# A change to a kernel

A Trainium2 kernel in Tile for eight cores. Each change is traced through the code before it is run; then its result is given, and at the end why.

## The inputs

From the reference program:

~~~python
kernel_name = 'mk_seq_postln_d1_jaxref_r4_d491ce'
~~~

The reference program's inputs, by name, type and shape, before any split over the cores:

~~~text
L0_attn_x: bfloat16 [2, 2048, 256]
L0_attn_Wq_w: bfloat16 [256, 256]
L0_attn_Wq_b: bfloat16 [256]
L0_attn_Wk_w: bfloat16 [256, 256]
L0_attn_Wk_b: bfloat16 [256]
L0_attn_Wv_w: bfloat16 [256, 256]
L0_attn_Wv_b: bfloat16 [256]
L0_attn_convq_w: bfloat16 [256, 256, 3]
L0_attn_convq_b: bfloat16 [256]
L0_attn_convk_w: bfloat16 [256, 256, 3]
L0_attn_convk_b: bfloat16 [256]
L0_attn_qproj_w: bfloat16 [256, 512]
L0_attn_qproj_b: bfloat16 [256]
L0_attn_kproj_w: bfloat16 [256, 512]
L0_attn_kproj_b: bfloat16 [256]
L0_attn_tau1_w: bfloat16 [512, 1, 3]
L0_attn_tau1_b: bfloat16 [512]
L0_attn_tau2_w: bfloat16 [16, 512, 1]
L0_attn_tau2_b: bfloat16 [16]
L0_attn_del1_w: bfloat16 [512, 1, 3]
L0_attn_del1_b: bfloat16 [512]
L0_attn_del2_w: bfloat16 [16, 512, 1]
L0_attn_del2_b: bfloat16 [16]
L0_attn_out_w: bfloat16 [256, 256]
L0_attn_out_b: bfloat16 [256]
L0_ffn_weight: bfloat16 [256, 256]
L0_ffn_bias: bfloat16 [256]
L0_ffn_delta_w: bfloat16 [256, 8]
L0_ffn_delta_act: bfloat16 [1]
~~~

## The kernel

This version passes the check below. Parts that the changes do not touch are left out, as marked.

~~~python
from concourse import mybir
import concourse.bass as bass
f32 = mybir.dt.float32
bf16 = mybir.dt.bfloat16
i32 = mybir.dt.int32
ACT = mybir.ActivationFunctionType
ALU = mybir.AluOpType
AX = mybir.AxisListType
L, D = 2048, 256
GROUPS = [list(range(8))]
UQ = 256
NU = 16
# ... lines 13 to 23 left out
def kernel(tc, ins, outs):
    nc = tc.nc
    I = {k.replace("L0_attn_", "").replace("L0_ffn_", "f_"): v for k, v in ins.items()}
    out = outs[0]
    x = I["x"]
    pid = nc.partition_id()
    a_ = nc.snap(pid // 4)
    g_ = nc.snap(pid % 4)
    dr = nc.dram_tensor("gates", [8, 32, 512], bf16)
    with tc.tile_pool(name="sb", bufs=1) as sb, tc.tile_pool(
        name="wk", bufs=2
    ) as wk, tc.tile_pool(name="ps", bufs=1, space=bass.MemoryType.PSUM) as ps:
        def psA(shape, dt=f32):
            return ps.tile(shape, dt, name="psA", tag="A", bufs=2)
        def psB(shape, dt=f32):
# ... lines 39 to 54 stand in the diff
        nc.scalar.dma_start(out=P_sb[64:128, :], in_=I["kproj_w"][:, :])
        nc.scalar.dma_start(out=P_sb[0:64, :], in_=I["qproj_w"][:, :])
        for n, e in (("k", nc.sync), ("q", nc.scalar)):
            C_sb[n] = sb.tile([128, 2, 768], bf16, name="C_" + n)
            e.dma_start(
                out=C_sb[n][:], in_=I["conv%s_w" % n].rearrange("(oc p) i j -> p oc (i j)", p=128)
            )
        for n in ("k", "q"):
            W_sb[n] = sb.tile([128, 2, 256], bf16, name="W_" + n)
            nc.sync.dma_start(
                out=W_sb[n][:], in_=I["W%s_w" % n].rearrange("(ic p) c -> p ic c", p=128)
            )
        ident = sb.tile([128, 128], bf16, name="ident")
        zero = sb.tile([128, 512], bf16, name="zero")
        nc.vector.memset(zero[:], 0.0)
        nc.vector.memset(ident[:], 1.0)
        nc.gpsimd.affine_select(
            out=ident[:], in_=ident[:], compare_op=ALU.is_equal, fill=0.0, base=0,
            pattern=[[-1, 128]], channel_multiplier=1,
        )
        b1 = sb.tile([128, 8], bf16, name="b1")
        for k, n in enumerate(("tau1_b", "del1_b")):
            nc.gpsimd.dma_start(
                out=b1[:, 4 * k : 4 * k + 4].rearrange("p (cc par) -> p cc par", cc=2),
                in_=I[n].rearrange("(cc p par) -> p cc par", cc=2, p=128),
            )
        Wt2 = sb.tile([32, 512], bf16, name="Wt2")
        nc.gpsimd.dma_start(out=Wt2[0:16, :], in_=I["tau2_w"].rearrange("h c one -> h (c one)"))
        nc.gpsimd.dma_start(out=Wt2[16:32, :], in_=I["del2_w"].rearrange("h c one -> h (c one)"))
        b2 = sb.tile([32, 1], bf16, name="b2")
        nc.gpsimd.dma_start(out=b2[0:16, :], in_=I["tau2_b"].rearrange("(h one) -> h one", one=1))
        nc.gpsimd.dma_start(out=b2[16:32, :], in_=I["del2_b"].rearrange("(h one) -> h one", one=1))
        bqk = {}
        for n, e in (("k", nc.gpsimd), ("q", nc.sync)):
            t = sb.tile([128, 2, 2], bf16, name="bb_" + n)
            e.dma_start(out=t[:, 0, :], in_=I["W%s_b" % n].rearrange("(ic p) -> p ic", p=128))
            e.dma_start(out=t[:, 1, :], in_=I["conv%s_b" % n].rearrange("(ic p) -> p ic", p=128))
            pb = sb.tile([128, 1], bf16, name="pb_" + n)
            for half in range(2):
                e.dma_start(
                    out=pb[64 * half : 64 * half + 64, :],
                    in_=I["%sproj_b" % n].rearrange("(h one) -> h one", one=1),
                )
            bqk[n] = (t, pb)
        Wv_sb = sb.tile([64, 256], bf16, name="Wv_sb")
        nc.sync.dma_start(out=Wv_sb[:], in_=I["Wv_w"][:, :])
        ow_sb = sb.tile([128, 2, 256], bf16, name="ow_sb")
        fw_sb = sb.tile([128, 2, 256], bf16, name="fw_sb")
        dw_sb = sb.tile([128, 2, 8], bf16, name="dw_sb")
# ... lines 104 to 110 stand in the diff
            nc.sync.dma_start(out=fw_sb[:], in_=I["f_weight"].rearrange("(oc p) c -> p oc c", p=128))
            nc.sync.dma_start(out=dw_sb[:], in_=I["f_delta_w"].rearrange("(oc p) c -> p oc c", p=128))
            nc.sync.dma_start(
                out=da_sb[:], in_=I["f_delta_act"].rearrange("(a b) -> a b", a=1).to_broadcast([128, 1])
            )
            nc.sync.dma_start(
                out=ob_sb[:], in_=I["out_b"].rearrange("(a b) -> a b", a=1).to_broadcast([128, 256])
            )
# ... lines 119 to 125 stand in the diff
                    "one p qb c -> (one p) qb c"
                ),
            )
# ... lines 129 to 136 stand in the diff
            QX = sb.tile([128, 2, 2048], bf16, name="QX")
            KX = sb.tile([128, 2, 2048], bf16, name="KX")
            scl = sb.tile([32, 1], f32, name="scl")
            nc.vector.memset(scl[:], 0.5)
            nc.vector.memset(scl[0:16, :], 0.125)
            W2T = sb.tile([128, 8, 32], bf16, name="W2T")
            nc.vector.memset(W2T[:], 0.0)
            cb = {n: sb.tile([128, 1], f32, name="cb_" + n) for n in "qk"}
            for n in "qk":
                nc.vector.memset(cb[n][:], 0.0)
            for b in (32, 96):
                nc.vector.memset(cb["q"][b : b + 16], 1.0)
                nc.vector.memset(cb["q"][b : b + 1], 0.0)
# ... lines 150 to 159 stand in the diff
                for n in range(4):
                    for cc in range(2):
                        nc.tensor.transpose(
                            pt[:, cc, 128 * n : 128 * n + 128],
                            x_sb[:, 4 * g4 + n, 128 * cc : 128 * cc + 128],
# ... lines 165 to 171 stand in the diff
            xo = sb.tile([128, 2, 514], bf16, name="xo")
            nc.vector.tensor_copy(xo[:], xT[:, :, bass.ds(g_ * 512 + 1, 514)])
            b1f = sb.tile([128, 8], f32, name="b1f")
            nc.vector.tensor_copy(b1f[:], b1[:])
            b2h = sb.tile([32, 1], f32, name="b2h")
# ... lines 177 to 194 stand in the diff
                nc.tensor.transpose(
                    pt[:, i, :], Wt2[:, cc * 256 + par : cc * 256 + 256 : 2], ident[0:32, 0:32]
                )
            nc.vector.tensor_copy(W2T[:, 0:4, 0:16], pt[:, :, 0:16])
            nc.vector.tensor_copy(W2T[:, 4:8, 16:32], pt[:, :, 16:32])
            PT = sb.tile([128, 4, 128], bf16, name="PT")
# ... lines 201 to 207 stand in the diff
                pb_ = psB([128, 2, 3, 64])
                for qk, n in enumerate(("q", "k")):
                    hs = slice(64 * qk, 64 * qk + 64)
                    for j in range(3):
                        for oc in range(2):
                            nc.tensor.matmul(
                                pb_[:, qk, j, :],
                                lhsT=C_sb[n][:, oc, ic * 384 + j : ic * 384 + 384 : 3],
                                rhs=PT[:, 2 + oc, hs],
                                start=(oc == 0), stop=(oc == 1 and j != 1),
                            )
                        if j == 1:
                            nc.tensor.matmul(
                                pb_[:, qk, j, :], lhsT=ident[:], rhs=PT[:, ic, hs], start=False, stop=True
                            )
                nc.vector.tensor_copy(Bh[:, ic], pb_[:])
                nc.vector.tensor_tensor(Bl[:, ic], pb_[:], Bh[:, ic], op=ALU.subtract)
            Ah = sb.tile([128, 2, 2, 3, 64], bf16, name="Ah")
            Al = sb.tile([128, 2, 2, 3, 64], bf16, name="Al")
            def foldA(cc):
                pa_ = psB([128, 2, 192])
                for qk, n in enumerate(("q", "k")):
                    k = 0
                    for ic in range(2):
                        for bt in (Bh, Bl):
                            nc.tensor.matmul(
                                pa_[:, qk, :], lhsT=W_sb[n][:, ic, 128 * cc : 128 * cc + 128],
                                rhs=bt[:, ic, qk].rearrange("p j h -> p (j h)"),
                                start=(k == 0), stop=(k == 3),
                            )
                            k += 1
                nc.vector.tensor_copy(Ah[:, cc].rearrange("p a j h -> p a (j h)"), pa_[:])
                nc.vector.tensor_tensor(
# ... lines 241 to 257 stand in the diff
            nc.vector.tensor_scalar(td[:], tg[:], scl[:], scl[:], op0=ALU.mult, op1=ALU.add)
            with tc.collective(replica_groups=GROUPS, shared_outs=[dr[:]], sems=1) as cc_:
                (recv,) = cc_.sems
                inc = cc_.remote_dma_broadcast_einops(dr[:], td[:], remote_sem=recv, repeat="R p f -> S R p f")
                cc_.wait_inc(recv, inc, acquire=[dr[:]])
            tb = sb.tile([128, 2, 512], bf16, name="tb")
# ... lines 264 to 274 stand in the diff
                    ident[:].rearrange("q (ap hh d) -> q ap hh d", hh=2, d=16),
                )
            btot, bed = {}, {}
            def biases(n):
# ... lines 279 to 298 stand in the diff
                nc.vector.tensor_copy(bc[:, 0:4], pbz[:])
                nc.vector.tensor_copy(bc[:, 4:5], pbias[:])
                tot = sb.tile([128, 1], f32, name="btot_" + n)
                nc.vector.tensor_reduce(tot[:], bc[:], axis=AX.X, op=ALU.add)
                btot[n], bed[n] = tot, bc
# ... lines 304 to 314 stand in the diff
                                t0 = 512 * (2 * pair + half) + j + 1
                                nc.tensor.matmul(
                                    pp[64 * half : 64 * half + 64, :], lhsT=at[:, cc, qk, j, :],
                                    rhs=xT[:, cc, t0 : t0 + 512], start=(k == 0), stop=(k == 11),
                                )
                            k += 1
                return pp
            def edge(n, pair, pp):
                if pair == 0:
                    nc.vector.tensor_tensor(pp[0:64, 0:1], pp[0:64, 0:1], bed[n][0:64, 0:1], op=ALU.subtract)
                else:
                    nc.vector.tensor_tensor(
                        pp[64:128, 511:512], pp[64:128, 511:512], bed[n][64:128, 2:3], op=ALU.subtract
                    )
            def kpieces(pair, pp):
                edge("k", pair, pp)
                nc.scalar.activation(hi["k"][:, pair], pp[:], ACT.Identity, bias=btot["k"][:])
# ... lines 332 to 351 stand in the diff
                e.tensor_tensor(qf[:, pair, cs], qp[:, pair, cs], tb[:, pair, cs], op=ALU.mult)
                nc.scalar.copy(hi["q"][:, pair, cs], qf[:, pair, cs])
                e.tensor_tensor(lo["q"][:, pair, cs], qf[:, pair, cs], hi["q"][:, pair, cs], op=ALU.subtract)
            def qrep(pair, ch):
                cs = slice(256 * ch, 256 * ch + 256)
                for p in range(2):
                    pq = psB([128, 2, 256])
                    for half in range(2):
                        for m, t in enumerate((hi, lo)):
                            nc.tensor.matmul(
                                pq[:, half], lhsT=sel[:, m, half, p, :], rhs=t["q"][:, pair, cs],
                                start=(m == 0), stop=(m == 1),
                            )
                    dst = QX[:, p, 1024 * pair : 1024 * pair + 1024].rearrange("q (a b) -> q a b", a=2)[:, :, cs]
                    nc.scalar.activation(dst, pq[:], ACT.Identity, bias=cb["q"][:])
# ... lines 367 to 388 stand in the diff
                nc.gpsimd.memset(t[:], 0.0)
            VX = sb.tile([128, 16, 4, 32], bf16, name="VX")
            nc.gpsimd.memset(VX[:], 1.0)
# ... lines 392 to 401 stand in the diff
                    nc.tensor.transpose(pt[:, cc, :], Wv_sb[:, 128 * cc : 128 * cc + 128], ident[0:64, 0:64])
                nc.scalar.copy(WvT[:], pt[:])
            def vproj(hf):
                pv = psB([128, 8, 64])
                for n in range(8):
                    for cc in range(2):
                        t0 = 2 + 128 * (8 * hf + n)
                        nc.tensor.matmul(
                            pv[:, n, :], lhsT=xT[:, cc, t0 : t0 + 128], rhs=WvT[:, cc, :],
                            start=(cc == 0), stop=(cc == 1),
                        )
                nc.scalar.copy(
                    VX[:, 8 * hf : 8 * hf + 8, :, 0:16], pv[:].rearrange("p n (h d) -> p n h d", h=4)
                )
            def q1():
                pq1 = project("q", 1)
# ... lines 418 to 447 stand in the diff
                for qb in range(4):
                    nc.gpsimd.tensor_tensor(xres[:, qb], xr[:, qb], obf[:], op=ALU.add)
            sca = sb.tile([128, 17], f32, name="sca")
            scb = sb.tile([128, 17], f32, name="scb")
            rscb = sb.tile([128, 17], f32, name="rscb")
            wmul = sb.tile([128, 16], f32, name="wmul")
            fwf = sb.tile([128, 512], f32, name="fwf")
            def scales():
                nc.scalar.activation(sca[:, 0:16].rearrange("p (a b) -> p a b", a=2), dw_sb[:], ACT.Tanh, scale=4.0)
                nc.scalar.activation(sca[:, 16:17], da_sb[:], ACT.Tanh, scale=4.0)
                nc.scalar.activation(scb[:], sca[:], ACT.Exp, scale=0.34657359027997264)
                nc.scalar.activation(rscb[:], sca[:], ACT.Exp, scale=-0.34657359027997264)
                nc.gpsimd.tensor_scalar(wmul[:], scb[:, 0:16], scb[:, 16:17], None, op0=ALU.mult)
                nc.gpsimd.tensor_copy(fwf[:], fw_sb[:].rearrange("p a b -> p (a b)"))
            def quantise(dst, src, nb, inv_extra, mul_extra, e, sfx):
                am = wk.tile([128, nb], f32, name="am" + sfx)
                s3 = src.rearrange("p (b k) -> p b k", k=32)
                nc.vector.tensor_reduce(am[:], s3, axis=AX.X, op=ALU.max, apply_absolute_value=True)
                e.tensor_scalar(am[:], am[:], 1e-30, None, op0=ALU.max)
                pw = wk.tile([128, nb], f32, name="pw" + sfx)
# ... lines 468 to 470 left out
                iv = wk.tile([128, nb], f32, name="iv" + sfx)
                nc.vector.reciprocal(iv[:], pw[:])
                if len(inv_extra.shape) == 2 and inv_extra.shape[1] == 1:
                    e.tensor_scalar(iv[:], iv[:], inv_extra, 4.0, op0=ALU.mult, op1=ALU.mult)
                else:
                    nc.vector.scalar_tensor_tensor(iv[:], iv[:], 4.0, inv_extra, op0=ALU.mult, op1=ALU.mult)
                if mul_extra is not None:
                    e.tensor_tensor(pw[:], pw[:], mul_extra, op=ALU.mult)
                e.tensor_scalar(pw[:], pw[:], 0.25, None, op0=ALU.mult)
                xs = wk.tile([128, nb * 32], f32, name="xs" + sfx)
                e.tensor_tensor(
                    xs[:].rearrange("p (b k) -> p b k", k=32), s3,
                    iv[:].unsqueeze(2).to_broadcast([128, nb, 32]), op=ALU.mult,
                )
                e.tensor_scalar(xs[:], xs[:], 6.0, -6.0, op0=ALU.min, op1=ALU.max)
                yield
                mg = wk.tile([128, nb * 32], f32, name="mg" + sfx)
# ... lines 488 to 490 left out
                e.tensor_scalar(mg[:], mg[:], 1.0, 6291456.0, op0=ALU.max, op1=ALU.mult)
                e.tensor_tensor(xs[:], xs[:], mg[:], op=ALU.add)
                e.tensor_tensor(xs[:], xs[:], mg[:], op=ALU.subtract)
                e.tensor_tensor(
                    dst.rearrange("p (b k) -> p b k", k=32), xs[:].rearrange("p (b k) -> p b k", k=32),
                    pw[:].unsqueeze(2).to_broadcast([128, nb, 32]), op=ALU.mult,
                )
            fwq = sb.tile([128, 2, 256], bf16, name="fwq")
            fwT = sb.tile([128, 2, 256], bf16, name="fwT")
            wq = quantise(
                fwq[:].rearrange("p a b -> p (a b)"), fwf[:], 16, rscb[:, 0:16], wmul[:], nc.gpsimd, "w"
            )
            def fwt(dc):
                pt = psB([128, 2, 128], bf16)
                for oc in range(2):
                    nc.tensor.transpose(pt[:, oc, :], fwq[:, oc, 128 * dc : 128 * dc + 128], ident[:])
                nc.scalar.copy(fwT[:, dc, :].rearrange("p (a b) -> p a b", a=2), pt[:])
            Osb = {}
# ... lines 509 to 515 stand in the diff
                q0 = UQ * qs + 128 * qt
                b = 64 * hh
                tl = psA([128, 1024])
                for c in range(2):
                    k0 = 1024 * kh + 512 * c
                    nc.tensor.matmul(
                        tl[:, 512 * c : 512 * c + 512], lhsT=QX[b : b + 64, p, q0 : q0 + 128],
                        rhs=KX[b : b + 64, p, k0 : k0 + 512], start=True, stop=True,
                    )
                nc.vector.tensor_reduce(mx[:, qt, hh, kh : kh + 1], tl[:], axis=AX.X, op=ALU.max)
                if s == 3 and hh == 1:
# ... lines 527 to 529 left out
            def mpath(u):
                qs, p = divmod(u, 2)
                q0 = UQ * qs
                mn = mneg[u % 2]
                pm = psB([128, 256])
                for qt in range(2):
                    nc.tensor.matmul(
                        pm[:, 128 * qt : 128 * qt + 128], lhsT=mn[:, qt, :], rhs=ident[:], start=True, stop=True
                    )
                for hh in range(2):
                    r = 64 * hh + 32
                    nc.scalar.copy(QX[r : r + 1, p, q0 : q0 + UQ], pm[r : r + 1, :])
            Pt = {}
            def SB(j, c):
                u, s = divmod(j, 4)
                qs, p = divmod(u, 2)
                q0 = UQ * qs
                for hh in (1, 0) if c == 0 else (0, 1):
                    tl = psB([128, 2, UQ])
                    for kk in range(2):
                        kt = 4 * s + 2 * c + kk
                        b = 64 * hh
                        nc.tensor.matmul(
                            tl[:, kk, :], lhsT=KX[b : b + 64, p, 128 * kt : 128 * kt + 128],
                            rhs=QX[b : b + 64, p, q0 : q0 + UQ], start=True, stop=True,
                        )
                    pt_ = wk.tile([128, 2, UQ], bf16, name="Pt", bufs=12)
                    nc.scalar.activation(pt_[:], tl[:], ACT.Exp)
                    Pt[j, c, hh] = pt_
            def PV(j, c):
# ... lines 560 to 567 stand in the diff
                        q4 = 2 * hh + kk
                        nc.tensor.matmul(
                            po[32 * q4 : 32 * q4 + 32, :], lhsT=VX[:, kt, 2 * p + hh, :],
                            rhs=Pt[j, c, hh][:, kk, :], start=(kt < 2), stop=(kt >= 14),
                            skip_group_check=True,
# ... lines 573 to 602 stand in the diff
                ag = wk.tile([128, 2], f32, name="ag" + sfx)
                nc.vector.bn_aggr(ag[:], st[:])
                rs = wk.tile([128, 1], f32, name="rs" + sfx)
                nc.gpsimd.tensor_scalar(rs[:], ag[:, 1:2], 1e-5, None, op0=ALU.add)
                nc.gpsimd.tensor_tensor(rs[:], rs[:], mhalf[:], op=ALU.pow)
# ... lines 608 to 626 stand in the diff
                y1 = wk.tile([128, 256], f32, name="y1")
                e.tensor_scalar(y1[:], y[:], ag[:, 0:1], rs[:], op0=ALU.subtract, op1=ALU.mult)
                yield 2
                xq = wk.tile([128, 256], bf16, name="xq")
                for _ in quantise(xq[:], y1[:], 8, rscb[:, 16:17], None, e, "a"):
                    yield 2
                yb = wk.tile([128, 256], f32, name="yb")
                nc.gpsimd.tensor_tensor(yb[:], y1[:], fb_sb[:], op=ALU.add)
                yield 3
                pt_ = psB([128, 2, 128], bf16)
                for dc in range(2):
                    nc.tensor.transpose(pt_[:, dc, :], xq[:, 128 * dc : 128 * dc + 128], ident[:])
                xqT = wk.tile([128, 2, 128], bf16, name="xqT")
                nc.scalar.copy(xqT[:], pt_[:])
                yield 1
                pz = psB([128, 256])
                for dc in range(2):
                    nc.tensor.matmul(pz[:], lhsT=xqT[:, dc, :], rhs=fwT[:, dc, :], start=(dc == 0), stop=(dc == 1))
                z = wk.tile([128, 256], f32, name="z")
                nc.vector.tensor_tensor(z[:], pz[:], yb[:], op=ALU.add)
                ag, rs = ln_stats(z[:], "b")
                zo = wk.tile([128, 256], bf16, name="zo")
                e.tensor_scalar(zo[:], z[:], ag[:, 0:1], rs[:], op0=ALU.subtract, op1=ALU.mult)
                ev = wk.tile([128, 8, 256], bf16, name="ev")
# ... lines 651 to 653 left out
                    c_.wait_inc(rv, inc, acquire=[ev[:]])
                for b in range(2):
                    (nc.sync, nc.scalar)[b if qb == 3 else 0].dma_start(
                        out=out[b, 512 * qb : 512 * qb + 512, :].rearrange("(g p) c -> p g c", p=128),
                        in_=ev[:, 4 * b : 4 * b + 4, :],
                    )
            todo = {}
            def at(step, f, *args):
                todo.setdefault(step, []).append((f, args))
            def chain(step, gen):
# ... lines 664 to 673 stand in the diff
            at(5, qsplit, 1, 0, nc.gpsimd)
            at(7, qrep, 1, 0)
            at(9, qsplit, 1, 1, nc.gpsimd)
            at(11, qrep, 1, 1)
            at(12, owt, 0)
            at(13, owt, 1)
            at(14, resid)
            at(15, scales)
            at(16, next, wq, None)
            at(18, next, wq, None)
            at(22, fwt, 0)
            at(23, fwt, 1)
            LAG = 5
            last = 64 + LAG + 1
            i = 0
            while i <= last or any(k >= i for k in todo):
                j = i - LAG
                if i < 64:
                    SA(i, 0)
                if 0 <= j < 64:
                    SB(j, 0)
                if 0 <= j - 1 < 64:
                    PV(j - 1, 0)
                if i < 64:
                    SA(i, 1)
                if i % 4 == 0 and 4 <= i <= 64:
                    mpath(i // 4 - 1)
                if 0 <= j < 64:
# ... lines 702 to 711 stand in the diff
~~~

## The check

Each version is built for the chip and then run in the instruction-level simulator with its race detector on. The run must end, and the outputs must be finite and agree with the reference within bounds. A version can fail by a data race, a semaphore race, a deadlock, NaN or inf, wrong values, a read of memory that it has not written, or a refusal by the build. The simulator fills memory that was never written with NaN and refuses most reads of bytes that still belong to an earlier tile. Tile gives a tile its slot at its first write; tiles of one tag take their slots in the order in which the code first writes them, while other ready work may be reordered; a deadlock over slots is found when the kernel is built.

## Change 1, to the kernel above

~~~diff
--- before.py
+++ after.py
@@ -39,16 +39,16 @@
             return ps.tile(shape, dt, name="psB", tag="B", bufs=3)
         def psO(shape, dt=f32):
             return ps.tile(shape, dt, name="psO", tag="O", bufs=1)
+        wd = sb.tile([128, 2, 2, 6], bf16, name="wd")
+        for k, n in enumerate(("tau1_w", "del1_w")):
+            (nc.sync, nc.scalar)[k].dma_start(
+                out=wd[:, k], in_=I[n].rearrange("(cc p par) one j -> p cc (par one j)", cc=2, p=128)
+            )
         x_sb = sb.tile([128, 16, 256], bf16, name="x_sb")
         for q, e in enumerate((nc.sync, nc.scalar, nc.sync, nc.scalar)):
             e.dma_start(
                 out=x_sb[:, 4 * q : 4 * q + 4, :],
                 in_=x[0, 512 * q : 512 * q + 512, :].rearrange("(n p) c -> p n c", p=128),
-            )
-        wd = sb.tile([128, 2, 2, 6], bf16, name="wd")
-        for k, n in enumerate(("tau1_w", "del1_w")):
-            (nc.gpsimd, nc.sync)[k].dma_start(
-                out=wd[:, k], in_=I[n].rearrange("(cc p par) one j -> p cc (par one j)", cc=2, p=128)
             )
         C_sb, W_sb = {}, {}
         P_sb = sb.tile([128, 512], bf16, name="P_sb")
@@ -104,7 +104,7 @@
         da_sb = sb.tile([128, 1], bf16, name="da_sb")
         ob_sb = sb.tile([128, 256], bf16, name="ob_sb")
         fb_sb = sb.tile([128, 256], bf16, name="fb_sb")
-        bv_sb = sb.tile([64, 4], bf16, name="bv_sb")
+        bv_sb = sb.tile([128, 2], bf16, name="bv_sb")
         xr = sb.tile([128, 4, 256], bf16, name="xr")
         def late_loads():
             nc.sync.dma_start(out=ow_sb[:], in_=I["out_w"].rearrange("(oc p) c -> p oc c", p=128))
@@ -119,7 +119,7 @@
             nc.sync.dma_start(
                 out=fb_sb[:], in_=I["f_bias"].rearrange("(a b) -> a b", a=1).to_broadcast([128, 256])
             )
-            nc.sync.dma_start(out=bv_sb[:], in_=I["Wv_b"].rearrange("(r p) -> p r", p=64))
+            nc.sync.dma_start(out=bv_sb[:], in_=I["Wv_b"].rearrange("(r p) -> p r", p=128))
             nc.sync.dma_start(
                 out=xr[:],
                 in_=x.rearrange("one (qb g p) c -> (one g) p qb c", g=4, p=128)[bass.ds(g_, 1)].rearrange(
@@ -129,8 +129,15 @@
         E = mybir.EngineType
         with tc.manual_schedule(engines={E.PE, E.Activation, E.DVE, E.Pool}):
             warm = psO([128, 512])
-            for _ in range(10):
-                nc.tensor.matmul(warm[:], lhsT=zero[:, 0:128], rhs=zero[:], start=True, stop=True)
+            def dummies(n, t=None):
+                for _ in range(n):
+                    nc.tensor.matmul(
+                        (warm if t is None else t)[:, 256:512], lhsT=zero[:, 0:128], rhs=zero[:, 0:256],
+                        start=True, stop=True, skip_group_check=True,
+                    )
+            gdum = sb.tile([1, 1], bf16, name="gdum")
+            nc.scalar.activation(gdum[:], zero[0:1, 0:1], ACT.Gelu)
+            dummies(14)
             xT = sb.tile([128, 2, 2052], bf16, name="xT")
             nc.vector.memset(xT[:, :, 0:2], 0.0)
             nc.vector.memset(xT[:, :, 2050:2052], 0.0)
@@ -150,10 +157,10 @@
                 nc.vector.memset(cb["k"][b : b + 1], 1.0)
             sel = sb.tile([128, 4, 2, 2, 128], bf16, name="sel")
             nc.gpsimd.memset(sel[:], 0.0)
-            dg = sb.tile([128, 24, 128], bf16, name="dg")
+            dg = sb.tile([128, 18, 128], bf16, name="dg")
             wdf = sb.tile([128, 24], f32, name="wdf")
             nc.vector.tensor_copy(wdf[:], wd[:].rearrange("p a b c -> p (a b c)"))
-            for i in range(24):
+            for i in range(18):
                 nc.vector.tensor_scalar(dg[:, i, :], ident[:], wdf[:, i : i + 1], None, op0=ALU.mult)
             for g4 in range(4):
                 pt = psB([128, 2, 512], bf16)
@@ -165,7 +172,8 @@
                             ident[:],
                         )
                 dst = xT[:, :, 2 + 512 * g4 : 2 + 512 * g4 + 512]
-                if g4 % 2:
+                dummies(2)
+                if g4 != 1:
                     nc.scalar.copy(dst, pt[:])
                 else:
                     nc.vector.tensor_copy(dst, pt[:])
@@ -177,18 +185,29 @@
             nc.vector.tensor_scalar(b2h[:], b2[:], 0.5, None, op0=ALU.mult)
             gl = sb.tile([128, 8, 512], bf16, name="gl")
             pg = psO([32, 512])
-            def conv(i):
+            def conv_pe(i):
                 pd = psA([128, 512])
                 for j in range(3):
                     nc.tensor.matmul(
                         pd[:], lhsT=dg[:, 3 * i + j, :], rhs=xo[:, (i // 2) % 2, j : j + 512],
                         start=(j == 0), stop=(j == 2),
                     )
-                nc.scalar.activation(gl[:, i, :], pd[:], ACT.Gelu, bias=b1f[:, i : i + 1])
-            def w2(i):
-                nc.tensor.matmul(pg[:], lhsT=W2T[:, i, :], rhs=gl[:, i, :], start=(i == 0), stop=(i == 7))
-            conv(0)
-            conv(1)
+                return pd
+            def conv_ew(i, e):
+                acc = sb.tile([128, 512], f32, name="acc%d" % i)
+                cc = (i // 2) % 2
+                e.tensor_scalar(acc[:], xo[:, cc, 0:512], wdf[:, 3 * i : 3 * i + 1], None, op0=ALU.mult)
+                for j in (1, 2):
+                    e.scalar_tensor_tensor(
+                        acc[:], xo[:, cc, j : j + 512], wdf[:, 3 * i + j : 3 * i + j + 1], acc[:],
+                        op0=ALU.mult, op1=ALU.add,
+                    )
+                return acc
+            def gelu(i, t):
+                nc.scalar.activation(gl[:, i, :], t[:], ACT.Gelu, bias=b1f[:, i : i + 1])
+            def w2(i, first, last):
+                nc.tensor.matmul(pg[:], lhsT=W2T[:, i, :], rhs=gl[:, i, :], start=first, stop=last)
+            c6 = conv_ew(6, nc.vector)
             pt = psB([128, 4, 32], bf16)
             for i in range(4):
                 cc, par = i // 2, i % 2
@@ -201,7 +220,20 @@
             pt = psB([128, 4, 128], bf16)
             for k in range(4):
                 nc.tensor.transpose(pt[:, k, :], P_sb[:, 128 * k : 128 * k + 128], ident[:])
+            c7 = conv_ew(7, nc.vector)
             nc.vector.tensor_copy(PT[:], pt[:])
+            gelu(0, conv_pe(0))
+            gelu(1, conv_pe(1))
+            gelu(2, conv_pe(2))
+            w2(0, True, False)
+            gelu(3, conv_pe(3))
+            gelu(6, c6)
+            w2(1, False, False)
+            gelu(4, conv_pe(4))
+            w2(2, False, False)
+            gelu(5, conv_pe(5))
+            w2(3, False, False)
+            gelu(7, c7)
             Bh = sb.tile([128, 2, 2, 3, 64], bf16, name="Bh")
             Bl = sb.tile([128, 2, 2, 3, 64], bf16, name="Bl")
             def foldB(ic):
@@ -241,17 +273,12 @@
                     Al[:, cc].rearrange("p a j h -> p a (j h)"), pa_[:],
                     Ah[:, cc].rearrange("p a j h -> p a (j h)"), op=ALU.subtract,
                 )
-            for i in range(2, 8):
-                conv(i)
-                w2(i - 2)
-                if i == 3:
-                    foldB(0)
-                if i == 4:
-                    foldB(1)
-                if i == 6:
-                    foldA(0)
-            w2(6)
-            w2(7)
+            foldB(0)
+            for i in (6, 4, 5, 7):
+                w2(i, False, i == 7)
+            foldB(1)
+            foldA(0)
+            foldA(1)
             tg = sb.tile([32, 512], f32, name="tg")
             nc.scalar.activation(tg[:], pg[:], ACT.Tanh, bias=b2h[:], scale=0.5)
             td = sb.tile([32, 512], bf16, name="td")
@@ -264,11 +291,10 @@
             for pair in range(2):
                 for half in range(2):
                     src = dr[bass.ds(a_ * 4 + (2 * pair + half), 1), bass.ds(g_ * 4, 4), :]
-                    (nc.sync, nc.scalar)[half].dma_start(
+                    (nc.sync, nc.gpsimd)[half].dma_start(
                         out=tb[64 * half : 64 * half + 64, pair, :],
                         in_=src.rearrange("one h t -> (one h) t").unsqueeze(1).to_broadcast([4, 16, 512]),
                     )
-            foldA(1)
             for s, r0 in ((2, 0), (2, 16), (3, 48), (0, 0), (0, 48), (1, 16)):
                 nc.vector.tensor_copy(
                     sel[:, s].rearrange("q a p (hh r) -> q (a p) hh r", hh=2)[:, :, :, r0 : r0 + 16],
@@ -279,20 +305,20 @@
                 qk = "qk".index(n)
                 bt_, pbias = bqk[n]
                 pbz = psB([128, 4])
-                for half in range(2):
-                    o = pbz[64 * half : 64 * half + 64]
-                    for j in range(3):
-                        k = 0
-                        for ic in range(2):
-                            for bt in (Bh, Bl):
+                for j in range(3):
+                    k = 0
+                    for ic in range(2):
+                        for bt in (Bh, Bl):
+                            for half in range(2):
                                 nc.tensor.matmul(
-                                    o[:, j : j + 1], lhsT=bt[:, ic, qk, j, :], rhs=bt_[:, 0, ic : ic + 1],
-                                    start=(k == 0), stop=(k == 3),
+                                    pbz[64 * half : 64 * half + 64, j : j + 1], lhsT=bt[:, ic, qk, j, :],
+                                    rhs=bt_[:, 0, ic : ic + 1], start=(k == 0), stop=(k == 3),
                                 )
-                                k += 1
-                    for oc in range(2):
+                            k += 1
+                for oc in range(2):
+                    for half in range(2):
                         nc.tensor.matmul(
-                            o[:, 3:4], lhsT=PT[:, 2 + oc, 64 * qk : 64 * qk + 64],
+                            pbz[64 * half : 64 * half + 64, 3:4], lhsT=PT[:, 2 + oc, 64 * qk : 64 * qk + 64],
                             rhs=bt_[:, 1, oc : oc + 1], start=(oc == 0), stop=(oc == 1),
                         )
                 bc = sb.tile([128, 5], f32, name="bc_" + n)
@@ -304,11 +330,12 @@
             hi = {n: sb.tile([128, 2, 512], bf16, name="hi_" + n) for n in "qk"}
             lo = {n: sb.tile([128, 2, 512], bf16, name="lo_" + n) for n in "qk"}
             qp = sb.tile([128, 2, 512], f32, name="qp")
-            def project(n, pair):
+            def project(n, pair, ccs=(0, 1), pp=None):
                 qk = "qk".index(n)
-                pp = psB([128, 512])
-                k = 0
-                for cc in range(2):
+                if pp is None:
+                    pp = psB([128, 512])
+                k = 6 * ccs[0]
+                for cc in ccs:
                     for at in (Ah, Al):
                         for j in range(3):
                             for half in range(2):
@@ -332,20 +359,31 @@
                 nc.vector.scalar_tensor_tensor(
                     lo["k"][:, pair], pp[:], btot["k"][:], hi["k"][:, pair], op0=ALU.add, op1=ALU.subtract
                 )
-            def krep(pair):
+            def krep(pair, p, pool, half_ev):
+                pk = [psB([128, 512]) for _ in range(2)] if pool == "B" else psA([128, 2, 512])
+                for m, t in enumerate((hi, lo)):
+                    for half in range(2):
+                        hb = slice(64 * half, 64 * half + 64)
+                        nc.tensor.matmul(
+                            pk[half][:] if pool == "B" else pk[:, half],
+                            lhsT=sel[hb, 2 + m, half, p, :], rhs=t["k"][hb, pair],
+                            start=(m == 0), stop=(m == 1),
+                        )
+                for half in range(2):
+                    dst = KX[:, p, 1024 * pair + 512 * half : 1024 * pair + 512 * half + 512]
+                    src = pk[half][:] if pool == "B" else pk[:, half]
+                    if half == half_ev:
+                        nc.vector.tensor_scalar(dst, src, cb["k"][:], None, op0=ALU.add)
+                    else:
+                        nc.scalar.activation(dst, src, ACT.Identity, bias=cb["k"][:])
+            def kdelta(pair):
                 for p in range(2):
-                    pk = psA([128, 2, 512])
-                    for half in range(2):
-                        for m, t in enumerate((hi, lo)):
-                            nc.tensor.matmul(
-                                pk[:, half], lhsT=sel[:, 2 + m, half, p, :], rhs=t["k"][:, pair],
-                                start=(m == 0), stop=(m == 1),
-                            )
-                    dst = KX[:, p, 1024 * pair : 1024 * pair + 1024].rearrange("q (a b) -> q a b", a=2)
-                    if p == 0:
-                        nc.scalar.activation(dst, pk[:], ACT.Identity, bias=cb["k"][:])
-                    else:
-                        nc.vector.tensor_scalar(dst, pk[:], cb["k"][:], None, op0=ALU.add)
+                    for hh in range(2):
+                        src = dr[bass.ds(a_ * 4 + 2 * pair, 2), bass.ds(g_ * 4 + (16 + 2 * p + hh), 1), :]
+                        (nc.sync, nc.gpsimd)[p if pair == 0 else 0].dma_start(
+                            out=KX[64 * hh + 33 : 64 * hh + 34, p, 1024 * pair : 1024 * pair + 1024],
+                            in_=src.rearrange("r one t -> one r t"),
+                        )
             qf = sb.tile([128, 2, 512], f32, name="qf")
             def qsplit(pair, ch, e):
                 cs = slice(256 * ch, 256 * ch + 256)
@@ -367,22 +405,17 @@
             pk0 = project("k", 0)
             biases("k")
             kpieces(0, pk0)
-            pk1 = project("k", 1)
-            kpieces(1, pk1)
-            krep(0)
-            krep(1)
-            for p in range(2):
-                for hh in range(2):
-                    src = dr[bass.ds(a_ * 4, 4), bass.ds(g_ * 4 + (16 + 2 * p + hh), 1), :]
-                    nc.sync.dma_start(
-                        out=KX[64 * hh + 33 : 64 * hh + 34, p, :], in_=src.rearrange("r one t -> one r t")
-                    )
             pq0 = project("q", 0)
+            krep(0, 0, "A", 1)
+            krep(0, 1, "A", 1)
+            kdelta(0)
             biases("q")
             edge("q", 0, pq0)
             nc.scalar.activation(qp[:, 0], pq0[:], ACT.Identity, bias=btot["q"][:])
+            pk1 = project("k", 1, (0,))
             qsplit(0, 0, nc.vector)
             qrep(0, 0)
+            project("k", 1, (1,), pk1)
             late_loads()
             mneg = [sb.tile([128, 2, 128], bf16, name="mneg%d" % i) for i in range(2)]
             for t in mneg:
@@ -392,10 +425,8 @@
             WvT = sb.tile([128, 2, 64], bf16, name="WvT")
             mhalf = sb.tile([128, 1], f32, name="mhalf")
             nc.gpsimd.memset(mhalf[:], -0.5)
-            selO = sb.tile([128, 2, 64], bf16, name="selO")
-            selL = sb.tile([128, 2, 64], bf16, name="selL")
-            nc.gpsimd.memset(selO[:], 0.0)
-            nc.gpsimd.memset(selL[:], 0.0)
+            selN = sb.tile([128, 34], bf16, name="selN")
+            nc.gpsimd.memset(selN[:], 0.0)
             def wvt():
                 pt = psB([128, 2, 64], bf16)
                 for cc in range(2):
@@ -418,30 +449,29 @@
                 edge("q", 1, pq1)
                 nc.scalar.activation(qp[:, 1], pq1[:], ACT.Identity, bias=btot["q"][:])
             def selectors():
-                for t, off in ((selO, 0), (selL, 16)):
-                    for p in range(2):
-                        for q4 in range(4):
-                            c0 = (2 * p + q4 // 2) * 16
-                            nc.gpsimd.affine_select(
-                                out=t[32 * q4 : 32 * q4 + 32, p, c0 : c0 + 16],
-                                in_=t[32 * q4 : 32 * q4 + 32, p, c0 : c0 + 16],
-                                compare_op=ALU.not_equal, fill=1.0, base=-off,
-                                pattern=[[-1, 16]], channel_multiplier=1,
-                            )
-            owT = sb.tile([64, 4, 256], bf16, name="owT")
-            def owt(oc):
-                pt = psB([64, 4, 128], bf16)
-                for r in range(4):
-                    nc.tensor.transpose(pt[:, r, :], ow_sb[:, oc, 64 * r : 64 * r + 64], ident[:])
-                nc.scalar.copy(owT[:, :, 128 * oc : 128 * oc + 128], pt[:])
+                for q4 in range(4):
+                    hh = q4 // 2
+                    rows = slice(32 * q4, 32 * q4 + 32)
+                    for c0, w, off in ((16 * hh, 16, 0), (32 + hh, 1, 16)):
+                        nc.gpsimd.affine_select(
+                            out=selN[rows, c0 : c0 + w], in_=selN[rows, c0 : c0 + w],
+                            compare_op=ALU.not_equal, fill=1.0, base=-off,
+                            pattern=[[-1, w]], channel_multiplier=1,
+                        )
+            owT = sb.tile([128, 2, 256], bf16, name="owT")
+            def owt(ch):
+                pt = psB([128, 2, 128], bf16)
+                for oc in range(2):
+                    nc.tensor.transpose(pt[:, oc, :], ow_sb[:, oc, 128 * ch : 128 * ch + 128], ident[:])
+                nc.scalar.copy(owT[:, ch, :].rearrange("p (a b) -> p a b", a=2), pt[:])
             obf = sb.tile([128, 256], f32, name="obf")
             xres = sb.tile([128, 4, 256], f32, name="xres")
             def resid():
                 pob = psB([128, 256])
-                for r in range(4):
+                for r in range(2):
                     nc.tensor.matmul(
-                        pob[:], lhsT=bv_sb[:, r : r + 1].to_broadcast([64, 128]), rhs=owT[:, r, :],
-                        start=(r == 0), stop=(r == 3),
+                        pob[:], lhsT=bv_sb[:, r : r + 1].to_broadcast([128, 128]), rhs=owT[:, r, :],
+                        start=(r == 0), stop=(r == 1),
                     )
                 nc.scalar.copy(obf[:], pob[:])
                 nc.gpsimd.tensor_tensor(obf[:], obf[:], ob_sb[:], op=ALU.add)
@@ -509,7 +539,7 @@
             def SA(i, hh):
                 u, s = divmod(i, 4)
                 qs, p = divmod(u, 2)
-                qt, kh = divmod(s, 2)
+                qt, kh = divmod(s, 2) if u else (s % 2, s // 2)
                 if s == 0 and hh == 0:
                     Osb["mx", u] = wk.tile([128, 2, 2, 2], f32, name="mx", bufs=3)
                 mx = Osb["mx", u]
@@ -560,8 +590,8 @@
                 u, s = divmod(j, 4)
                 qs, p = divmod(u, 2)
                 if s == 0 and c == 0:
-                    Osb["ps", u] = psO([128, UQ])
-                po = Osb["ps", u]
+                    Osb["ps", u] = psO([128, 512])
+                po = Osb["ps", u][:, 0:UQ]
                 for kk in range(2):
                     for hh in range(2):
                         kt = 4 * s + 2 * c + kk
@@ -573,30 +603,31 @@
                         )
                 if s == 3 and c == 1:
                     ob = wk.tile([128, UQ], bf16, name="Osb", bufs=3)
-                    nc.scalar.copy(ob[:], po[:])
+                    nc.scalar.copy(ob[:], po)
                     Osb["sb", u] = ob
             snd = {}
-            def norm(qs):
+            def norm(u):
+                qs, p = divmod(u, 2)
                 qb, h = divmod(qs, 2)
-                if h == 0:
-                    snd[qb] = wk.tile([64, 8, 128], bf16, name="snd")
-                pn = psB([64, 2, UQ])
-                for k, sl in enumerate((selO, selL)):
-                    for p in range(2):
-                        nc.tensor.matmul(
-                            pn[:, k, :], lhsT=sl[:, p, :], rhs=Osb["sb", 2 * qs + p][:],
-                            start=(p == 0), stop=(p == 1),
-                        )
-                rl = wk.tile([64, UQ], f32, name="rl")
-                nc.vector.reciprocal(rl[:], pn[:, 1, :])
+                if p == 0 and h == 0:
+                    snd[qb] = wk.tile([128, 8, 64], bf16, name="snd")
+                pn = psB([128, 2, 34])
+                for t in range(2):
+                    nc.tensor.matmul(
+                        pn[:, t, :], lhsT=Osb["sb", u][:, 128 * t : 128 * t + 128], rhs=selN[:],
+                        start=True, stop=True,
+                    )
+                rl = wk.tile([128, 2, 2], f32, name="rl")
+                nc.vector.reciprocal(rl[:], pn[:, :, 32:34])
                 nc.vector.tensor_tensor(
-                    snd[qb][:, 2 * h : 2 * h + 2, :],
-                    pn[:, 0, :].rearrange("p (a b) -> p a b", a=2),
-                    rl[:].rearrange("p (a b) -> p a b", a=2), op=ALU.mult,
-                )
-                (nc.vector if qs == 7 else nc.gpsimd).tensor_copy(
-                    snd[qb][:, 4 + 2 * h : 4 + 2 * h + 2, :], snd[qb][:, 2 * h : 2 * h + 2, :]
-                )
+                    snd[qb][:, 2 * h : 2 * h + 2, 32 * p : 32 * p + 32].rearrange("q t (h d) -> q t h d", h=2),
+                    pn[:, :, 0:32].rearrange("q t (h d) -> q t h d", h=2),
+                    rl[:].unsqueeze(3).to_broadcast([128, 2, 2, 16]), op=ALU.mult,
+                )
+                if p == 1:
+                    (nc.vector if u == 15 else nc.gpsimd).tensor_copy(
+                        snd[qb][:, 4 + 2 * h : 4 + 2 * h + 2, :], snd[qb][:, 2 * h : 2 * h + 2, :]
+                    )
             def ln_stats(y, sfx):
                 st = wk.tile([128, 6], f32, name="st" + sfx)
                 nc.vector.bn_stats(st[:], y)
@@ -608,19 +639,27 @@
                 return ag, rs
             def post(qb):
                 e = nc.vector if qb == 3 else nc.gpsimd
-                rc = wk.tile([64, 8, 128], bf16, name="rc")
+                rc = wk.tile([128, 8, 64], bf16, name="rc")
                 with tc.collective(replica_groups=GROUPS, shared_outs=[rc[:]], sems=1) as c_:
                     (rv,) = c_.sems
                     inc = c_.remote_dma_broadcast_einops(
                         rc[:], snd[qb][:], remote_sem=rv, rearrange="R p S t -> S p R t"
                     )
                     c_.wait_inc(rv, inc, acquire=[rc[:]])
-                own = wk.tile([64, 4, 128], bf16, name="own")
-                e.tensor_copy(own[:], rc[:, bass.ds(a_ * 4, 4), :])
-                yield 4
+                own = wk.tile([128, 256], bf16, name="own")
+                e.tensor_copy(
+                    own[:].rearrange("p (r c) -> p r c", r=4), rc[:, bass.ds(a_ * 4, 4), :]
+                )
+                yield 3
+                pt_ = psB([128, 2, 128], bf16)
+                for ch in range(2):
+                    nc.tensor.transpose(pt_[:, ch, :], own[:, 128 * ch : 128 * ch + 128], ident[:])
+                oT = wk.tile([128, 2, 128], bf16, name="oT")
+                nc.scalar.copy(oT[:], pt_[:])
+                yield 1
                 ph = psB([128, 256])
-                for r in range(4):
-                    nc.tensor.matmul(ph[:], lhsT=own[:, r, :], rhs=owT[:, r, :], start=(r == 0), stop=(r == 3))
+                for ch in range(2):
+                    nc.tensor.matmul(ph[:], lhsT=oT[:, ch, :], rhs=owT[:, ch, :], start=(ch == 0), stop=(ch == 1))
                 y = wk.tile([128, 256], f32, name="y")
                 nc.vector.tensor_tensor(y[:], ph[:], xres[:, qb], op=ALU.add)
                 ag, rs = ln_stats(y[:], "a")
@@ -664,10 +703,19 @@
                 n = next(gen, None)
                 if n is not None:
                     at(step + n, chain, step + n, gen)
+            def k1a():
+                kpieces(1, pk1)
+            def k1b(p):
+                krep(1, p, "B", -1)
+                if p == 1:
+                    kdelta(1)
+            at(0, k1a)
             at(0, qsplit, 0, 1, nc.gpsimd)
-            at(1, wvt)
-            at(1, qrep, 0, 1)
-            at(2, vproj, 0)
+            at(1, k1b, 0)
+            at(1, k1b, 1)
+            at(2, wvt)
+            at(2, qrep, 0, 1)
+            at(3, vproj, 0)
             at(3, vproj, 1)
             at(4, selectors)
             at(4, q1)
@@ -702,10 +750,14 @@
                     SB(j, 1)
                 if 0 <= j - 1 < 64:
                     PV(j - 1, 1)
-                    if (j - 1) % 8 == 7:
-                        at(i + (j < 64), norm, (j - 1) // 8)
+                    if j < 64:
+                        dummies(1, Osb["ps", (j - 1) // 4])
+                    if (j - 1) % 4 == 3:
+                        at(i + (j < 64), norm, (j - 1) // 4)
                     if (j - 1) % 16 == 15:
                         at(i + (j < 64), lambda s, q: chain(s, post(q)), i + (j < 64), (j - 1) // 16)
+                elif i < 64:
+                    dummies(8)
                 for f, args in todo.pop(i, []):
                     f(*args)
                 i += 1
~~~

### Trace

1. Hunks in order.
 - `wd` loads move ahead of `x_sb`, on sync/scalar.
 - `bv_sb` becomes [128, 2].
 - `warm` is now written by a helper `dummies(n, t=None)`; `gdum` is added.
 - `dg` shrinks to 18 rows; the g4 loop gains `dummies(2)` and a new evacuation split.
 - `conv` splits into `conv_pe` (tag A) and `conv_ew` (SBUF); `w2` takes explicit flags on `pg` (tag O).
 - The fold order changes, and the `tb` loads use sync/gpsimd.
 - `biases` interleaves halves; `project` can be split by `ccs`; `krep` uses K=64 row tiles on tag A or B; `kdelta` splits the KX row loads.
 - `selN`, `owT`, `resid`, `norm` and `post` move to a token-major layout.
 - `SA` alters qt/kh for u=0.
 - The PV tile becomes [128, 512] in tag O, with `po` as columns 0:256.
 - The schedule adds `k1a`, `k1b`, and two `dummies` calls in the main loop.

2. PSUM space. Tag A has 2 slots of [128, 1024] f32, two banks each, so 4 banks. Tag B has 3 slots of one bank. Tag O has `bufs=1`, and [128, 512] f32 is 2048 bytes, one bank. The sum is 8 of 8.

3. The 18-row `dg`. `conv_pe(i)` reads `dg[:, 3*i+j]`. It is called for i = 0 to 5, so the last row is 17. Convolutions 6 and 7 use `wdf` columns 18 to 23, inside its 24. In `conv_ew`, `acc` is written by `tensor_scalar` before `scalar_tensor_tensor` reads it, all in SBUF on the Vector engine. The slices `xo[:, cc, j:j+512]` end at 514, the width of `xo`. Legal and written.

4. The `w2` group on `pg`. Order: 0 (start), 1, 2, 3, then 6, 4, 5, 7, with `last` at 7. All eight appear, and each `gl` row is written by its `gelu` earlier in the text. The accumulation is complete, provided `pg` obtains its slot.

5. Who else holds the O slot? `warm = psO([128, 512])` takes the only slot at its first write, in `dummies(14)`. It is written again by `dummies(2)` in each of four g4 trips. `pg = psO([32, 512])` follows, first written by `w2(0, True, False)`. For `pg` to get the slot, `warm` must be released, and a release depends on all of a tile's accessors. Is any access to `warm` later than `w2(0, ...)`?

6. Main loop by hand: `LAG = 5`, `j = i - LAG`. At i=0, j=-5 and j-1=-6, so `if 0 <= j - 1 < 64` is false and `elif i < 64: dummies(8)` runs. With no `t`, the target is `(warm if t is None else t)[:, 256:512]`, which is `warm`. At i=5, j-1=-1 and the same branch runs. At i=6, j-1=0 and the PV branch is taken. So 6 trips × 8 = 48 matmuls write `warm` after `pg` has been written and read. No printed line rebinds `warm`.

7. The wait this makes. `w2(0, True, False)` on the Tensor engine needs the O slot. The slot frees only when all accessors of `warm` are done, among them the 48 matmuls of i=0..5. Those are on the Tensor engine after `w2(0)`, inside `tc.manual_schedule(engines={E.PE, ...})`, which keeps that engine in written order. Even without that order, the attention work of the loop needs `KX`, fed by `kdelta` and `tb` through `dr`, which comes from `tg`, which reads `pg`. With the PE order kept, the matmul that must release the slot stands behind the one waiting for it. That is a cycle over one slot, present on every schedule.

8. Does some other line close it? `bufs=1` for tag O stands in the diff's context. `psO` is used for `warm`, `pg` and the PV tiles only, and the PV tiles come after `pg`. Nothing closes it.

9. The second dummy call. `dummies(1, Osb["ps", (j - 1) // 4])` writes columns 256:512 of the PV bank with `start=True`. PV uses `start=(kt < 2)`, true only at s=0, c=0. The Trainium skill's PSUM page says a `first_mm` matmul clears the written-bits of the whole 2 KiB bank on every quadrant written, whichever columns it writes. The dummy covers 128 output partitions, so all four quadrants. After j-1=0 (s=0, c=1) it clears the bits; PV(1, 0), with kt=4 and 5 and `start=False`, then overwrites columns 0:256 instead of adding. The same happens after s=1 and s=2, so only the last four key tiles (kt 12 to 15) survive. `skip_group_check=True` silences the group check. Numerator and denominator both come from a quarter of the keys: finite but wrong. This second fault needs a build that succeeds.

10. Row-tiled `krep`. `sel[hb, ...]` with `t["k"][hb, pair]` starts at partition 0 or 64, both operands alike. Half 0 and half 1 write separate banks, `pk[0]`/`pk[1]` or the two 512-column halves of the A tile. Two row tiles of one tiling mode in one bank and quadrant, unordered, would collide; here they do not meet.

11. The split `project`. With `ccs=(1,)`, k begins at 6, so no start is set, and k reaches 11 for stop. `pk1` holds one B slot while `qrep` uses two others; `k1a` reads it at step 0 before `k1b` asks for two B tiles. B turns over.

12. `biases`: the two halves lie in different quadrants, and column j finishes before j+1 starts there. Clean.

13. `norm` and `post`: `pn` [128, 2, 34] takes lhsT `ob` columns (bf16) and `selN` [128, 34]. Columns 0:32 are values, 32:34 sums; `snd` gets 32 columns per p, and own column 64*r+32*p+16*hh+d matches the two 128-wide chunks of `owT`. `bv_sb` with p=128 fits `owT`. Lines 651 to 653 are left out and unchanged.

14. Weighing. The slot cycle of steps 5 to 8 is met at build, before any value exists; the cleared bits of step 9 would give wrong values if the build got past it. The forecast is a deadlock over the O slot.

Verdict before the run: it deadlocks (chance of passing: 3 in 100).

### Result

The version deadlocked.

~~~text
concourse.bass_interp.DeadlockException: Deadlock detected!
Tile psO_314 (needed by I-352, InstMatmult from kernel.py::209) is waiting for a slot of tag 'O' of pool 'ps' (bufs=1); all of that tag's slots are held by psO_199.
If the tiles on a line above must be live at the same time, raise bufs= for their tag or give some of them another tag.
Core 0, ins I-354, InstMatmult from kernel.py::191 deadlocked waiting for instruction I-352, InstMatmult from kernel.py::209 to start in instruction I-354
Core 0, ins I-355, InstMatmult from kernel.py::191 deadlocked waiting for instruction I-354, InstMatmult from kernel.py::191 to start in instruction I-355
Core 0, ins I-356, InstMatmult from kernel.py::191 deadlocked waiting for instruction I-355, InstMatmult from kernel.py::191 to start in instruction I-356
Core 0, ins I-357, InstActivation from kernel.py::207 deadlocked waiting for instruction I-356, InstMatmult from kernel.py::191 to complete in instruction I-357
Core 0, ins I-358, InstActivation from kernel.py::207 deadlocked waiting for instruction I-357, InstActivation from kernel.py::207 to start in instruction I-358
Core 0, ins I-359, InstMatmult from kernel.py::209 deadlocked waiting for instruction I-356, InstMatmult from kernel.py::191 to start in instruction I-359
Core 0, ins I-359, InstMatmult from kernel.py::209 deadlocked waiting for instruction I-352, InstMatmult from kernel.py::209 to start in instruction I-359
Core 0, ins I-361, InstMatmult from kernel.py::191 deadlocked waiting for instruction I-359, InstMatmult from kernel.py::209 to start in instruction I-361
Core 0, ins I-362, InstMatmult from kernel.py::191 deadlocked waiting for instruction I-354, InstMatmult from concourse/kernel
~~~

## Trying a fix

Steps 5 to 8 found it: psO_199 is `warm`, psO_314 is `pg`, and I-352 at line 209 is `w2(0, True, False)`; the message is cut at its end. Step 9's cleared written-bits need mending too. Loop dummies need their own O tile between `pg` and PV.

~~~diff
--- before.py
+++ after.py
@@ -134,5 +134,5 @@
                     nc.tensor.matmul(
                         (warm if t is None else t)[:, 256:512], lhsT=zero[:, 0:128], rhs=zero[:, 0:256],
-                        start=True, stop=True, skip_group_check=True,
+                        start=(t is None), stop=(t is None), skip_group_check=True,
                     )
             gdum = sb.tile([1, 1], bf16, name="gdum")
@@ -732,4 +732,5 @@
             at(22, fwt, 0)
             at(23, fwt, 1)
+            warm = psO([128, 512])
             LAG = 5
             last = 64 + LAG + 1
~~~

The old `warm` now ends before `pg`; the new one ends at i=5, before PV starts at i=6. Tag O stays one bank. In PV banks the dummy adds zeros to columns 256:512 without clearing bits, so columns 0:256 keep accumulating. Risks are a simulator objection to that unstarted write, and a fault in the reordered folds, row-tiled `krep` or token-major `norm` that the deadlock hid. Chance of passing: 77 in 100.

The patched version passed the check.

The pass confirms that both edits together build and give right values (the patched version was not run on a chip). The patch cures the slot cycle by giving the loop's `dummies(8)` a tile of their own, and it keeps every dummy matmul. No run tested the `start=(t is None)` edit alone, so the cleared written-bits rest on the PSUM rule. The new `stop` value was not tested alone either.

## Why change 1 failed

A slot is released only after the last access to its tile, and the engines named in `manual_schedule`, PE among them, keep the written order. The first rule is in the code's one-slot tag and in the message; the second is borne out by the message's chain. Before the change ten matmuls wrote `warm`, all ahead of `pg`, and nothing wrote it again. The patched version restores that order: the second `warm` is first written after the Tanh that reads `pg` and last written before the first PV tile.

The second rule is that of the written-bits in step 9. Before the change only the PV matmuls wrote a PV bank, and each quadrant had one start. With `start=False` the extra matmul clears nothing: in columns 256:512 it overwrites once and then adds zeros, and the sums in columns 0:256 stay.

On a chip. The build stops while the instructions are being ordered, so no program exists and nothing reaches a chip.

The trace in hindsight. The forecast of a deadlock was right, by the real cause. Steps 5 to 7 decided it; recounted, j - 1 runs from -6 to -1 over six trips, 48 matmuls.

One remark in step 7 does not hold: "Even without that order" points to the attention work, but the late dummies read only `zero` and need neither `KX` nor `dr`, so the cycle rests on the PE order alone. Also, `tb` feeds the queries in `qsplit`, not `KX`.

Step 9's second fault never ran in the failing version, because the build stopped first. The patched version removes it together with the cycle, so its pass does not show what values the uncured line would have given; by the PSUM rule only kt 12 to 15 would survive.

To carry over. When a tile of a `bufs=1` tag gains a later use, list every access to it and every other tile of that tag first written in between; a use of the first tile that must come after that first write closes a slot cycle, whether the written order of one engine or a data dependence puts it there. When a matmul is added to a bank that holds an open accumulation, check its start flag against the whole bank on the quadrants that it writes, not against its own columns.
